# A change to a kernel

A Trainium2 kernel in Tile for eight cores. Each change is traced through the code before it is run; then its result is given, and at the end why.

## The inputs

From the reference program:

~~~python
kernel_name = 'mk_prb_d1_jaxref_r8_1e1753'
~~~

The reference program's inputs, by name, type and shape, before any split over the cores:

~~~text
L0_attn_X: bfloat16 [2, 2048, 128]
L0_attn_Wq: bfloat16 [4, 128, 128]
L0_attn_Wk: bfloat16 [4, 128, 128]
L0_attn_Wv: bfloat16 [4, 128, 128]
L0_attn_Wg: bfloat16 [4, 128, 128]
L0_attn_Wo: bfloat16 [4, 128, 128]
L0_attn_W1: bfloat16 [4, 128, 256]
L0_attn_W2: bfloat16 [4, 256, 128]
L0_attn_ln_scale: bfloat16 [128]
L0_attn_ln_bias: bfloat16 [128]
L0_attn_gn_scale: bfloat16 [4, 128]
L0_attn_gn_bias: bfloat16 [4, 128]
L0_ffn_wg: bfloat16 [128, 8]
L0_ffn_W1: bfloat16 [8, 128, 512]
L0_ffn_b1: bfloat16 [8, 512]
L0_ffn_W2: bfloat16 [8, 512, 128]
L0_ffn_b2: bfloat16 [8, 128]
~~~

## The kernel

This version passes the check below. Parts that the changes do not touch are left out, as marked.

~~~python
import numpy as np
import ml_dtypes
from concourse import mybir
import concourse.bass as bass
F32 = mybir.dt.float32
F16 = mybir.dt.float16
I32 = mybir.dt.int32
BF = mybir.dt.bfloat16
ALU = mybir.AluOpType
ACT = mybir.ActivationFunctionType
AX = mybir.AxisListType
L, D, F, H, DH = 4, 128, 256, 8, 16
E, FE = 8, 512
EPS = 1e-5
CAP = int(4096 / 8 * 1.25) + 1
SLOTS = 128
NB, U = 4, 2
NU = NB // U
MAGIC = float(0x5F3759DF)
def input_shard_spec():
    return {"L0_attn_X": ("core_a", ("core_b", "hbm"), None)}
def _tables():
    f32 = np.float32
    gam = (1.0 - np.exp(np.linspace(np.log(1 / 32), np.log(1 / 64), H, dtype=f32))).astype(np.float64)
    t = np.arange(512, dtype=np.float64)
    gq = np.exp((t[:, None] - 256) * np.log(gam)[None, :])
    gk = np.exp(-(t[:, None] - 256) * np.log(gam)[None, :])
    inv = (1.0 / 10000.0 ** (np.arange(0, DH, 2, dtype=f32) / DH)).astype(f32)
    rot = np.zeros((8, 128, 2, 2, NB, 128), f32)
    for c in range(8):
        pos = (np.arange(512) + 512 * (c % 4)).astype(f32)
        ang = (pos[:, None] * inv[None, :]).astype(f32)
        cs, sn = np.cos(ang), np.sin(ang)
        cc = np.repeat(cs, 2, axis=1)
        sg = np.stack([-sn, sn], axis=-1).reshape(512, DH)
        for i, (g, s) in enumerate(((gq, 1.0), (gk, -1.0))):
            tc_ = (g[:, :, None] * cc[:, None, :]).reshape(NB, 128, D)
            ts_ = (g[:, :, None] * s * sg[:, None, :]).reshape(NB, 128, D)
            rot[c, :, i, 0] = tc_.transpose(1, 0, 2)
# ... lines 40 to 71 left out
def kernel(tc, ins, outs):
# ... lines 73 to 80 left out
    I = {k[3:]: v for k, v in ins.items()}
    V, A, P, T, S = nc.vector, nc.scalar, nc.gpsimd, nc.tensor, nc.sync
    grp = [list(range(8))]
    with tc.sbuf_pool(name="const", bufs=1) as cp, tc.sbuf_pool(name="work", bufs=2) as wp, \
            tc.psum_pool(name="px", bufs=1) as px:
        def mm(o, lhsT, rhs, start, stop=True):
            return T.matmul(o, lhsT=lhsT, rhs=rhs, start=start, stop=stop, skip_group_check=True)
        x = cp.tile([128, NB, D], BF, name="x")
        S.dma_start(out=x[:], in_=I["attn_X"][0].rearrange("(j p) d -> p j d", p=128))
        cb = cp.tile([128, 5, 128], BF, name="cb")
        vecb = cp.tile([128, 2 + 2 * L], BF, name="vecb")
        wqkv = cp.tile([128, L, 384], BF, name="wqkv")
        wg = cp.tile([128, L, D], BF, name="wg")
        wo = cp.tile([128, L, D], BF, name="wo")
        w1 = cp.tile([128, L, F], BF, name="w1")
        w2 = cp.tile([128, L, 2, D], BF, name="w2")
        rot = cp.tile([128, 2, 2, NB, 128], BF, name="rot")
        cf = cp.tile([128, 80], F32, name="cf")
        wgm = cp.tile([128, E], BF, name="wgm")
        sel_t = cp.tile([128, E, 128], BF, name="sel")
        b1_t = cp.tile([128, FE], BF, name="b1r")
        b2_t = cp.tile([128, D], BF, name="b2r")
# ... lines 103 to 106 left out
        w1m = cp.tile([128, E, FE], BF, name="w1m")
        w2m = cp.tile([128, E, 4, D], BF, name="w2m")
        pid = S.partition_id()
        def ld(eng, dst, src):
            eng.dma_start(out=dst, in_=src)
        def ld_l(eng, dst, name, ls):
            eng.dma_start(out=dst, in_=I["attn_" + name][ls].rearrange("l d f -> d l f"))
        dw = cp.tile([128, 8, 128], BF, name="dw")
        l0, l1 = slice(0, 1), slice(1, L)
        ld(A, cb[:], cb_d[:, :, :])
        for i in range(2):
            ld(A, vecb[:, i:i + 1], I["attn_ln_" + ("scale", "bias")[i]][:].rearrange("(p o) -> p o", o=1))
        ld_l(A, wqkv[:, l0, 128:256], "Wk", l0)
        ld_l(S, wqkv[:, l0, 256:384], "Wv", l0)
        ld_l(S, wqkv[:, l0, 0:128], "Wq", l0)
        for i in (1, 0):
            ld(S, rot[:, i], rot_d[bass.ds(pid, 1), :, i].rearrange("o p s j f -> p (o s) j f"))
        ld(S, cf[:], cf_d[bass.ds(pid, 1), :, :].rearrange("o p f -> p (o f)"))
        ld_l(S, wg[:, l0], "Wg", l0)
        ld_l(S, wo[:, l0], "Wo", l0)
        for i in range(2):
            ld(S, vecb[:, 2 + i * L:2 + L + i * L], I["attn_gn_" + ("scale", "bias")[i]][:, :].rearrange("l p -> p l"))
        ld(S, dw[:], dw_d[bass.ds(pid, 1)].rearrange("o p r f -> p (o r) f"))
        ld_l(S, w1[:, l0], "W1", l0)
# ... lines 131 to 142 left out
        def late_loads():
            for g in range(2):
                es = slice(4 * g, 4 * g + 4)
                ld(S, w1m[:, es], I["ffn_W1"][es].rearrange("e d f -> d e f"))
            for g in range(2):
                es = slice(4 * g, 4 * g + 4)
                ld(S, w2m[:, es], I["ffn_W2"][es].rearrange("e (c p) d -> p e c d", c=4))
# ... lines 150 to 152 left out
        LAT = {"PE": 190, "ACT": 170, "DVE": 150, "POOL": 90, "NET": 0, "IN": 0}
        FULL = 0.64
        SELF = {"PE": 0, "ACT": 170, "DVE": 115, "POOL": 90, "NET": 0, "IN": 0}
        class Plan:
            def __init__(self):
                self.ops, self.wr, self.rd, self.alts = [], {}, {}, {}
            def op(self, eng, cost, fn, r=(), w=(), at=None, tail=0, alt=()):
                i = len(self.ops)
                deps = set()
                for t in r:
                    deps.add(self.wr[t])
                for t in w:
                    if t in self.wr:
                        deps.add(self.wr[t])
                    deps.update(self.rd.get(t, ()))
                for t in r:
                    self.rd.setdefault(t, []).append(i)
                for t in w:
                    self.wr[t] = i
                    self.rd[t] = []
                banks = [t for t in (*r, *w) if t == "m" or t[0] in ("w", "bb", "X")]
                self.ops.append([eng, cost, fn, deps - {i}, at, tail, banks])
                if alt:
                    self.alts[i] = [(eng, cost, fn), *alt]
# ... lines 177 to 290 left out
            def emit(self):
                for i in self.order():
                    if self.ops[i][2] is not None:
                        self.ops[i][2]()
        plan = Plan()
        tiles = {}
        def tl(key, shape, dt, bufs=2):
            if key not in tiles:
                nm = "_".join(str(q) for q in (key[0],) + tuple(key[2:]))
                tiles[key] = wp.tile(shape, dt, name=nm, tag=nm, bufs=bufs)
            return tiles[key]
        def op(eng, cost, fn, r=(), w=(), at=None, tail=0, alt=()):
            plan.op(eng, cost, fn, r, w, at, tail, alt)
        def copy_op(n, dst, src, r, w, eng="ACT"):
            ways = [("ACT", act(n), lambda: A.activation(dst(), src, ACT.Copy)), ("DVE", vps(n), lambda: V.tensor_copy(dst(), src))]
            if eng == "DVE":
                ways.reverse()
            op(*ways[0], r=r, w=w, alt=ways[1:])
        def act(n, ptr=0, sb=0):
            return 51 + 0.833 * n + 93 * ptr + 43 * sb
        def vps(n, ptr=0):
            return 68 + 1.04 * n + 60 * ptr
        def vbf(n):
            return 68 + 0.52 * n
        nhalf = cp.tile([128, NB], F32, name="nhalf")
        zz = cp.tile([128, 256], BF, name="zz")
        warm = cp.tile([128, 1], F32, name="warm")
        st = cp.tile([128, NB, 6], F32, name="st0")
        mv = cp.tile([128, NB, 2], F32, name="mv0")
        ve = cp.tile([128, NB], F32, name="ve0")
        r0 = cp.tile([128, NB], F32, name="r0")
        v01 = cp.tile([128, NB], F32, name="v01")
        r01 = cp.tile([128, NB], F32, name="r01")
        xh0 = cp.tile([128, NB, D], BF, name="xh0")
        vec = cp.tile([128, 2 + 2 * L], F32, name="vec")
        lns, lnb = vec[:, 0:1], vec[:, 1:2]
        iota_i = cp.tile([128, E * SLOTS], I32, name="iota_i")
        iota = cp.tile([128, E * SLOTS], F16, name="iota")
        wv = wqkv[:, :, 256:384].rearrange("p l (h v) -> p l h v", h=H)
        vm = cp.tile([128, L, H], F32, name="vm")
        wos = cp.tile([128, L, 2, D], BF, name="wos")
        wsum = cp.tile([128, L, 2], F32, name="wsum")
        wrow = cp.tile([128, L, 4], BF, name="wrow")
        w2s = cp.tile([128, L, 2], F32, name="w2s")
        wot = cp.tile([128, L, 2, D], F32, name="wot")
        xn = cp.tile([128, NB, D], BF, name="xn")
        base = cp.tile([128, NB, D], F32, name="base")
        mean = [cp.tile([128, U], F32, name=f"mean{u}") for u in range(NU)]
        xt = [px.tile([128, U, D], F32, name=f"xres{u}") for u in range(NU)]
        xres = [t[:] for t in xt]
        bb = [px.tile([128, 512], F32, name=f"bb{u}") for u in range(NU)]
        wb = [px.tile([128, 512], F32, name=f"wb{i}") for i in range(3)]
        mb = px.tile([128, 512], F32, name="mb")
        wn = [0]
        W = U * 128
        G = U * H
        def bank():
            wn[0] += 1
            i = wn[0] % 3
            return wb[i], ("w", i)
# ... lines 351 to 353 left out
        def startup():
# ... lines 355 to 360 left out
            op("POOL", 976, lambda: P.tensor_copy(iota[:], iota_i[:]), r=["iota_i"], w=["iota"])
# ... lines 362 to 366 left out
            op("DVE", 71, lambda: V.tensor_scalar(v01[:], mv[:, :, 1], 1.0 + EPS, EPS * EPS, ALU.mult, ALU.add), r=mvs, w=["v01"])
            for u in range(NU):
                js = slice(U * u, U * u + U)
                op("POOL", 664, lambda js=js: P.tensor_tensor(r01[:, js], v01[:, js], nhalf[:, js], ALU.pow), r=["v01", "nhalf"], w=[("r01", u)])
            op("DVE", 71, lambda: V.tensor_scalar(ve[:], mv[:, :, 1], EPS, None, ALU.add), r=mvs, w=["ve"])
            op("POOL", 983, lambda: P.tensor_tensor(r0[:], ve[:], nhalf[:], ALU.pow), r=["ve", "nhalf"], w=["r0"])
            op("DVE", 70, lambda: V.tensor_copy(vec[:, 0:2], vecb[:, 0:2]), r=["ln"], w=["lnv"])
            op("DVE", 71, lambda: V.tensor_scalar(vec[:, 2:2 + L], vecb[:, 2:2 + L], 0.5 * 0.375, None, ALU.mult), r=["gn"], w=["gnv0"])
            op("DVE", 71, lambda: V.tensor_scalar(vec[:, 2 + L:], vecb[:, 2 + L:], 0.5, None, ALU.mult), r=["gn"], w=["gnv1"])
            for j in range(NB):
                op("DVE", 223, lambda j=j: V.tensor_scalar(xh0[:, j], x[:, j], mv[:, j, 0:1], r01[:, j:j + 1], ALU.subtract, ALU.mult),
                   r=[("r01", j // U), ("mv", j)], w=[("xh0", j)])
            for j in range(NB):
                op("DVE", 323, lambda j=j: V.tensor_scalar(xres[j // U][:, j % U], x[:, j], mv[:, j, 0:1], r0[:, j:j + 1], ALU.subtract, ALU.mult),
                   r=["r0"], w=[("X", j // U)])
            for u in range(NU):
                copy_op(256, lambda u=u: xn[:, U * u:U * u + U], xres[u], [("X", u)], [("xn", u)])
        def prep_v(l):
            wvt = "Wv0" if l == 0 else "WL"
            op("DVE", 202, lambda: V.tensor_reduce(vm[:, l], wv[:, l], axis=AX.X, op=ALU.add), r=[wvt], w=[("vm", l)])
            e, n, c = ("DVE", V, 202) if l == 0 else ("POOL", P, 400)
            op(e, 73 if l == 0 else 180, lambda: n.tensor_scalar(vm[:, l], vm[:, l], 1.0 / DH, None, ALU.mult), r=[("vm", l)], w=[("vm", l)])
            op(e, c, lambda: n.tensor_tensor(wv[:, l], wv[:, l], vm[:, l].unsqueeze(2).to_broadcast([128, H, DH]), ALU.subtract), r=[("vm", l), wvt], w=[("wv", l)])
        def prep_o(l):
            wt, w2t = ("Wo", "W2") if l == 0 else ("WL", "WL")
            for k in range(2):
                op("ACT", 390, lambda k=k: A.activation(wot[:, l, k], wo[:, l], ACT.Copy, scale=vec[:, 2 + k * L + l:3 + k * L + l], accum_out=wsum[:, l, k:k + 1]),
                   r=[wt, f"gnv{k}"], w=[("wot", l, k)])
            e, n = ("DVE", V) if l == 0 else ("POOL", P)
            big, small = (335, 70) if l == 0 else (800, 180)
            ts = [("wot", l, 0), ("wot", l, 1)]
            op(e, small, lambda: n.tensor_scalar(wsum[:, l], wsum[:, l], 1.0 / D, None, ALU.mult), r=ts, w=[("wsum", l)])
            op(e, big, lambda: n.tensor_tensor(wos[:, l], wot[:, l], wsum[:, l].unsqueeze(2).to_broadcast([128, 2, D]), ALU.subtract), r=ts + [("wsum", l)], w=[("wos", l)])
            op(e, small, lambda: n.tensor_copy(wrow[:, l, 0:2], wsum[:, l]), r=[("wsum", l)], w=[("wrow", l)])
            if l < L - 1:
                for k in range(2):
                    def f(k=k):
                        wj = wp.tile([128, D], BF, name="wj")
                        A.activation(wj[:], w2[:, l, k], ACT.Copy, accum_out=w2s[:, l, k:k + 1])
                    op("ACT", 293, f, r=[w2t], w=[("w2s", l, k)])
                ts2 = [("w2s", l, 0), ("w2s", l, 1)]
                op(e, small, lambda: n.tensor_scalar(w2s[:, l], w2s[:, l], 1.0 / D, None, ALU.mult), r=ts2, w=[("w2m", l)])
                op(e, big, lambda: n.tensor_tensor(w2[:, l], w2[:, l], w2s[:, l].unsqueeze(2).to_broadcast([128, 2, D]), ALU.subtract), r=[("w2m", l)], w=[("w2c", l)])
                op(e, small, lambda: n.tensor_copy(wrow[:, l, 2:4], w2s[:, l]), r=[("w2m", l), ("wrow", l)], w=[("wrow2", l)])
        def rms(l, u, n):
            X, key = xres[u], (l, u, n)
            ss = ("ss",) + key
            op("DVE", 198, lambda: V.bn_stats(tl(("s6", l, n, u), [128, 6], F32)[:], X[:, 0]), r=[("X", u)], w=[("s6",) + key])
            op("ACT", 251, lambda: A.activation(tl(("sj", l, n, u), [128, D], BF)[:], X[:, 1], ACT.Square, scale=float(D) ** -0.5,
                                                accum_out=tl(("ss", l, n, u), [128, U, 2], F32)[:, 1, 1:2]), r=[("X", u)], w=[ss + (1,)])
            op("DVE", 75, lambda: V.bn_aggr(tl(("ss", l, n, u), [128, U, 2], F32)[:, 0], tiles["s6", l, n, u][:]), r=[("s6",) + key], w=[ss + (0,)])
            op("DVE", 70, lambda: V.tensor_scalar(tl(("v1", l, n, u), [128, U], F32)[:], tiles["ss", l, n, u][:, :, 1], EPS, None, ALU.add), r=[ss + (0,), ss + (1,)], w=[("v1",) + key])
            op("POOL", 664, lambda: P.tensor_tensor(tl(("rr", l, n, u), [128, U], F32)[:], tiles["v1", l, n, u][:], nhalf[:, 0:U], ALU.pow), r=[("v1",) + key], w=[("rr",) + key])
            def xa():
                for i in range(U):
                    A.activation(tl(("xh", l, n, u), [128, U, D], BF)[:, i], X[:, i], ACT.Copy, scale=tiles["rr", l, n, u][:, i:i + 1])
            op("DVE", 335, lambda: V.tensor_tensor(tl(("xh", l, n, u), [128, U, D], BF)[:], X, tiles["rr", l, n, u][:].unsqueeze(2).to_broadcast([128, U, D]), ALU.mult),
               r=[("X", u), ("rr",) + key], w=[("xh",) + key], alt=[("ACT", 502, xa)])
        def transposed(l, u, n, src, rt, tp, tok):
            key = (l, u, n)
            def f():
                tb, xh = tp.bitcast(BF), src()
                for i in range(U):
                    T.transpose(tb[:, 128 * i:128 * i + 128], xh[:, i], ident)
            op("PE", 214, f, r=rt + ["cb"], w=[tok])
            def lt():
                return tl(("lnT", l, n, u), [128, W], BF)[:], tp.bitcast(BF)[:, 0:W]
            def ga():
                t, p = lt()
                A.activation(t, p, ACT.Identity, bias=lnb, scale=lns)
            def gd():
                t, p = lt()
                V.tensor_scalar(t, p, lns, lnb, ALU.mult, ALU.add)
            ways = [("ACT", 451, ga), ("DVE", 319, gd)]
            if u == 1:
                ways.reverse()
            op(*ways[0], r=[tok, "lnv", "table"], w=[("lnT",) + key], alt=ways[1:])
        def rotate(pool, i, l, u, dep):
            js = slice(U * u, U * u + U)
            def fa(n):
                n.tensor_tensor(tl(("ra", l, i, u), [128, U, 128], BF)[:], tiles["qkv", l, u][:, :, 128 * i:128 * i + 128], rot[:, i, 0, js], ALU.mult)
            def fb(n):
                src = tiles["qkv", l, u][:, :, 128 * i:128 * i + 128].rearrange("p j (a s) -> p j a s", s=2)[:, :, :, ::-1]
                n.tensor_tensor(tl(("rb", l, i, u), [128, U, 128], BF)[:].rearrange("p j (a s) -> p (j a) s", s=2), src,
                                rot[:, i, 1, js].rearrange("p j (a s) -> p (j a) s", s=2), ALU.mult)
            after = [("sent", l)] if i == 0 else []
            for nm, f in (("ra", fa), ("rb", fb)):
                ways = [("DVE", 202, lambda f=f: f(V)), ("POOL", 625, lambda f=f: f(P))]
                if pool:
                    ways.reverse()
                op(*ways[0], r=[dep, "rotk" if i == 1 else "rotq"] + after, w=[(nm, i, l, u)], alt=ways[1:] if i == 0 else ())
        def qkv_t(l, u):
            return tl(("qkv", l, u), [128, U, 384], BF)
        def rr_(l, i, u):
            return tiles["ra", l, i, u], tiles["rb", l, i, u]
        def layer_a(l):
            tqs, wvt = [], ("wv", l)
            wk, wq, wgt = ("Wk", "Wq", "Wg") if l == 0 else ("WL",) * 3
            for u in range(NU):
                if l:
                    rms(l, u, 0)
                tqs.append(bank())
            for u in range(NU):
                tq, tok = tqs[u]
                if l == 0:
# ... lines 472 to 476 left out
                def fkv(u=u, kv=kv):
                    for i in range(U):
                        mm(kv[:, i], tiles["lnT", l, 0, u][:, 128 * i:128 * i + 128], wqkv[:, l, 128:384], True)
                op("PE", 430, fkv, r=[("lnT", l, u, 0), wk, wvt], w=[("bb", u)])
                copy_op(256, lambda u=u: qkv_t(l, u)[:, :, 128:256], kv[:, :, 0:128], [("bb", u)], [("k", l, u)])
                rotate(False, 1, l, u, ("k", l, u))
                copy_op(256, lambda u=u: qkv_t(l, u)[:, :, 256:384], kv[:, :, 128:256], [("bb", u)], [("v", l, u)])
                def fq(u=u, tq=tq):
                    for i in range(U):
                        mm(tq[:, 128 * i:128 * i + 128], tiles["lnT", l, 0, u][:, 128 * i:128 * i + 128], wqkv[:, l, 0:128], True)
                op("PE", 214, fq, r=[("lnT", l, u, 0), wq], w=[tok])
                copy_op(256, lambda u=u: qkv_t(l, u)[:, :, 0:128], tq[:, 0:W].rearrange("p (j f) -> p j f", j=U), [tok], [("q", l, u)])
            sp, spt = bank()
            for u in range(NU):
                def fs(u=u):
                    for g in range(4):
                        rows = slice(32 * g, 32 * g + 32)
                        for i in range(U):
                            for a in range(2):
                                mm(sp[rows, 384:416], rr_(l, 1, u)[a][:, i, rows], qkv_t(l, u)[:, i, 256 + 32 * g:288 + 32 * g],
                                   u == 0 and i == 0 and a == 0, u == NU - 1 and i == U - 1 and a == 1)
                op("PE", 150, fs, r=[("ra", 1, l, u), ("rb", 1, l, u), ("v", l, u)], w=[spt])
            op("DVE", 102, lambda: V.tensor_tensor(tl(("se", l), [128, 32], BF)[:], sp[:, 384:416], par32, ALU.mult), r=[spt, "cf"], w=[("se", l)])
            op("POOL", 100, lambda: send(l, 0, exch[l][2][:], tiles["se", l][:], True), r=[("se", l), ("open", l)] + (["cnt_sent"] if l == 1 else []), w=[("sent", l)])
            op("NET", 2300, None, r=[("sent", l)], w=[("ev", l)])
            for u in range(NU):
                rotate(u == 0, 0, l, u, ("q", l, u))
            for b in range(NB - 1):
                def fp(b=b):
                    for g in range(4):
                        rows = slice(32 * g, 32 * g + 32)
                        for i in range(b + 1):
                            for a in range(2):
                                mm(sp[rows, 32 * b:32 * b + 32], rr_(l, 1, i // U)[a][:, i % U, rows], qkv_t(l, i // U)[:, i % U, 256 + 32 * g:288 + 32 * g],
                                   b == 0 and i == 0 and a == 0, i == b and a == 1)
                op("PE", 110 + 30 * b, fp, r=[t for u in range(NU) for t in (("ra", 1, l, u), ("rb", 1, l, u), ("v", l, u))], w=[spt])
            op("DVE", 469, lambda: V.tensor_tensor(tl(("sm", l), [128, NB - 1, 128], BF)[:].rearrange("p b (g f) -> p b g f", g=4),
                                                   sp[:, 0:96].rearrange("p (b f) -> p b f", b=NB - 1).unsqueeze(2).to_broadcast([128, NB - 1, 4, 32]),
                                                   bdm.rearrange("p (g f) -> p g f", g=4).unsqueeze(1).to_broadcast([128, NB - 1, 4, 32]), ALU.mult), r=[spt], w=[("sm", l)])
            for u in (1, 0):
                def ft(i_, c, u=u):
                    for i in range(U):
                        for a in range(2):
                            mm(bb[u][:, c + 128 * i:c + 128 * i + 128], rr_(l, i_, u)[a][:, i], ident, a == 0, a == 1)
                op("PE", 430, lambda ft=ft: ft(1, W), r=[("ra", 1, l, u), ("rb", 1, l, u)], w=[("bb", u)])
                for e in range(2):
                    def ka(u=u, e=e):
                        A.activation(tl(("kT", l, u), [128, 2, W], BF)[:, e], bb[u][:, W:2 * W], ACT.Copy, scale=par[:, e:e + 1])
                    def kd(u=u, e=e):
                        V.tensor_scalar(tl(("kT", l, u), [128, 2, W], BF)[:, e], bb[u][:, W:2 * W], par[:, e:e + 1], None, ALU.mult)
                    ways = [("ACT", 358, ka), ("DVE", 392, kd)]
                    if e == 1:
                        ways.reverse()
                    op(*ways[0], r=[("bb", u), "cf"], w=[(f"kT{e}", l, u)], alt=ways[1:])
                op("PE", 430, lambda ft=ft: ft(0, 0), r=[("ra", 0, l, u), ("rb", 0, l, u)], w=[("bb", u)])
                copy_op(256, lambda u=u: tl(("qT", l, u), [128, W], BF)[:], bb[u][:, 0:W], [("bb", u)], [("qT", l, u)])
            for u in (1, 0):
                for g in range(4):
                    at, tok = (bb[u], ("bb", u)) if g == 0 else bank()
                    rows = slice(32 * g, 32 * g + 32)
                    def fa(u=u, at=at, rows=rows):
                        kT, qT = tiles["kT", l, u], tiles["qT", l, u]
                        for i in range(U):
                            for e in range(2):
                                c = 256 * i + 128 * e
                                mm(at[:, c:c + 128], kT[rows, e, 128 * i:128 * i + 128], qT[rows, 128 * i:128 * i + 128], True)
                    op("PE", 115, fa, r=[("kT0", l, u), ("kT1", l, u), ("qT", l, u)], w=[tok], tail=300)
                    av = at[:].rearrange("p (a n) -> p a n", n=128)
                    am = ("am", l, g, u)
                    if (g + u) % 2 == 0:
                        op("DVE", 602, lambda am=am, av=av: V.tensor_tensor(tl(am, [128, 2 * U, 128], BF)[:], av, tri.unsqueeze(1).to_broadcast([128, 2 * U, 128]), ALU.mult), r=[tok], w=[am])
                    else:
                        ar = ("ar", l, g, u)
                        op("ACT", 478, lambda ar=ar, av=av: A.activation(tl(ar, [128, 2 * U, 128], BF)[:], av, ACT.Copy), r=[tok], w=[ar])
                        op("POOL", 579, lambda am=am, ar=ar: P.affine_select(tl(am, [128, 2 * U, 128], BF)[:], tiles[ar][:], pattern=[[0, 2 * U], [1, 128]],
                                                                            compare_op=ALU.is_ge, fill=0.0, base=0, channel_multiplier=-1), r=[ar], w=[am])
            for u in (1, 0):
                def fav(u=u, g0=0, g1=2):
                    y = bb[u]
                    for i in range(U):
                        j = U * u + i
                        if g0 == 0:
                            if j:
                                mm(y[:, 128 * i:128 * i + 128], tiles["qT", l, u][:, 128 * i:128 * i + 128], tiles["sm", l][:, j - 1], i == 0, False)
                            else:
                                mm(y[:, 0:16], tiles["am", l, 0, 0][:, 0], qkv_t(l, 0)[:, 0, 256:272], True, False)
                    for g in range(g0, g1):
                        for i in range(U):
                            for e in range(2):
                                h = 2 * g + e
                                if u == 0 and i == 0 and h == 0:
                                    continue
                                mm(y[:, 128 * i + 16 * h:128 * i + 16 * h + 16], tiles["am", l, g, u][:, 2 * i + e], qkv_t(l, u)[:, i, 256 + 16 * h:272 + 16 * h], False, False)
                op("PE", 430, lambda fav=fav: fav(), r=[("am", l, g, u) for g in range(2)] + [("sm", l), ("qT", l, u), ("v", l, u)], w=[("bb", u)])
                op("PE", 220, lambda fav=fav: fav(g0=2, g1=4), r=[("am", l, g, u) for g in range(2, 4)] + [("v", l, u)], w=[("bb", u)])
            for u in range(NU):
                gp, tok = bank()
                op("PE", 213, lambda u=u, gp=gp: mm(gp[:, 0:W], wg[:, l], tiles["lnT", l, 0, u][:], True), r=[("lnT", l, u, 0), wgt], w=[tok])
                op("ACT", 264, lambda u=u, gp=gp: A.activation(tl(("th", l, u), [128, W], BF)[:], gp[:, 0:W], ACT.Tanh, scale=0.5), r=[tok, "table"], w=[("th", l, u)])
                op("DVE", 335, lambda u=u, gp=gp: V.scalar_tensor_tensor(tl(("gT", l, u), [128, W], BF)[:], tiles["th", l, u][:], 1.0, gp[:, 0:W], ALU.add, ALU.mult),
                   r=[tok, ("th", l, u)], w=[("gT", l, u)])
        def layer_b(l):
            w1t = "W1" if l == 0 else "WL"
            s0p, tok = bank()
            def f0():
                for r in range(8):
                    mm(s0p[:, 0:32], dw[:, r], exch[l][2][:, r], r == 0, r == 7)
            op("PE", 230, f0, r=[("ev", l), "dw"], w=[tok])
            op("DVE", 202, lambda: V.tensor_tensor(tl(("s0", l), [128, 128], BF)[:].rearrange("p (g f) -> p g f", g=4), s0p[:, 0:32].unsqueeze(1).to_broadcast([128, 4, 32]),
                                                   bdm.rearrange("p (g f) -> p g f", g=4), ALU.mult), r=[tok], w=[("s0", l)])
            if l < L - 1:
                op("POOL", 60, lambda: open_exchange(l + 1), r=[("ev", l), ("sent", l)], w=[("open", l + 1)])
            for u in range(NU):
                y, X, bt, xt_ = bb[u], xres[u], ("bb", u), ("X", u)
                k = (l, u)
                def fy(u=u, y=y):
                    for i in range(U):
                        sl = slice(128 * i, 128 * i + 128)
                        mm(y[:, sl], tiles["qT", l, u][:, sl], tiles["s0", l][:], False)
                op("PE", 214, fy, r=[("s0", l), ("qT", l, u)], w=[bt])
                op("ACT", 264, lambda u=u, y=y: A.activation(tl(("sq", l, u), [128, W], F32)[:], y[:, 0:W], ACT.Square), r=[bt], w=[("sq",) + k])
                def tn(nm, u=u):
                    return tl((nm, l, u), [128, G], F32)
                op("DVE", 335, lambda u=u, tn=tn: V.tensor_reduce(tn("gv")[:], tiles["sq", l, u][:].rearrange("p (a v) -> p a v", v=DH), axis=AX.X, op=ALU.add), r=[("sq",) + k], w=[("gv",) + k])
                op("DVE", 77, lambda tn=tn: V.tensor_scalar(tn("gv")[:], tn("gv")[:], 1.0 / DH, EPS, ALU.mult, ALU.add), r=[("gv",) + k], w=[("gv",) + k])
                op("DVE", 77, lambda tn=tn: V.tensor_scalar(tn("gy")[:].bitcast(I32), tn("gv")[:].bitcast(I32), -0.5, MAGIC, ALU.mult, ALU.add), r=[("gv",) + k], w=[("gy",) + k])
                op("DVE", 85, lambda tn=tn: V.tensor_tensor(tn("gt")[:], tn("gy")[:], tn("gy")[:], ALU.mult), r=[("gy",) + k], w=[("gt",) + k])
                op("DVE", 85, lambda tn=tn: V.tensor_tensor(tn("gt")[:], tn("gt")[:], tn("gv")[:], ALU.mult), r=[("gt",) + k], w=[("gt",) + k])
                op("DVE", 85, lambda tn=tn: V.scalar_tensor_tensor(tn("gt")[:], tn("gt")[:], -10.0 / 3.0, tn("gt")[:], ALU.add, ALU.mult), r=[("gt",) + k], w=[("gt",) + k])
                op("DVE", 85, lambda tn=tn: V.scalar_tensor_tensor(tn("gy")[:], tn("gt")[:], 5.0, tn("gy")[:], ALU.add, ALU.mult), r=[("gt",) + k], w=[("gy",) + k])
                op("DVE", 335, lambda u=u, y=y, tn=tn: V.tensor_tensor(tl(("yn", l, u), [128, W], BF)[:].rearrange("p (a v) -> p a v", v=DH),
                                                                      y[:, 0:W].rearrange("p (a v) -> p a v", v=DH), tn("gy")[:].unsqueeze(2).to_broadcast([128, G, DH]), ALU.mult),
                   r=[bt, ("gy",) + k], w=[("yn",) + k])
                ytp = y[:, 256:384].bitcast(BF)
                def fx(u=u, ytp=ytp):
                    for i in range(U):
                        T.transpose(ytp[:, 128 * i:128 * i + 128], tiles["yn", l, u][:, 128 * i:128 * i + 128], ident)
                op("PE", 214, fx, r=[("yn",) + k], w=[bt])
                def fo(nm, c, u=u, X=X):
                    for i in range(U):
                        mm(X[:, i], tiles[nm, l, u][:, 128 * i:128 * i + 128], wos[:, l, c], False, c == 0)
                op("PE", 214, lambda fo=fo: fo("gT", 1), r=[("gT",) + k, ("wos", l)], w=[xt_])
                op("DVE", 202, lambda u=u, ytp=ytp: V.tensor_tensor(tl(("yg", l, u), [128, W], BF)[:], ytp[:, 0:W], tiles["gT", l, u][:], ALU.mult), r=[bt, ("gT",) + k], w=[("yg",) + k])
                op("PE", 214, lambda fo=fo: fo("yg", 0), r=[("yg",) + k, ("wos", l)], w=[xt_])
                if l == L - 1:
                    op("PE", 120, lambda u=u: mean_mm(l, u), r=[("yg",) + k, ("gT",) + k, ("wrow", l)], w=["m"])
                    op("DVE", 71, lambda u=u: V.tensor_tensor(mean[u][:], mean[u][:], mb[:, 0:U], ALU.add), r=["m", ("mean", u)], w=[("mean", u)])
                    js = slice(U * u, U * u + U)
                    op("DVE", 335, lambda u=u, js=js: V.tensor_tensor(base[:, js], base[:, js], mean[u][:].unsqueeze(2).to_broadcast([128, U, D]), ALU.add),
                       r=[("mean", u), "base"], w=[("base", u)])
            for u in range(NU):
                rms(l, u, 1)
            for u in range(NU):
                y, X, bt, xt_ = bb[u], xres[u], ("bb", u), ("X", u)
                k = (l, u)
                transposed(l, u, 1, (lambda u=u: tiles["xh", l, 1, u]), [("xh", l, u, 1)], y[:, 384:512], bt)
                hb, ht = bank()
                for c, hp, tok in ((0, y, bt), (1, hb, ht)):
                    op("PE", 213, lambda u=u, c=c, hp=hp: mm(hp[:, 0:W], w1[:, l, 128 * c:128 * c + 128], tiles["lnT", l, 1, u][:], True), r=[("lnT", l, u, 1), w1t], w=[tok])
                for c, hp, tok in ((0, y, bt), (1, hb, ht)):
                    first = l == 2 and u == 0 and c == 0
                    op("ACT", 264 + (1283 if first else 0), lambda u=u, c=c, hp=hp: A.activation(tl(("hT", l, u), [128, 2, W], BF)[:, c], hp[:, 0:W], ACT.Gelu_apprx_tanh),
                       r=[tok, "gelu" if l == 2 else "table"], w=[("hT", c) + k])
                def f2(c, u=u, X=X):
                    for i in range(U):
                        mm(X[:, i], tiles["hT", l, u][:, c, 128 * i:128 * i + 128], w2[:, l, c], False, c == 1)
                for c in range(2):
                    op("PE", 213, lambda f2=f2, c=c: f2(c), r=[("hT", c) + k] + ([("w2c", l)] if l < L - 1 else ["WL"]), w=[xt_])
                if l < L - 1:
                    op("PE", 220, lambda u=u: mean_mm(l, u), r=[("yg",) + k, ("gT",) + k, ("hT", 0) + k, ("hT", 1) + k, ("wrow", l), ("wrow2", l)], w=["m"])
                    if l == 0:
                        op("DVE", 70, lambda u=u: V.tensor_copy(mean[u][:], mb[:, 0:U]), r=["m"], w=[("mean", u)])
                    else:
                        op("DVE", 71, lambda u=u: V.tensor_tensor(mean[u][:], mean[u][:], mb[:, 0:U], ALU.add), r=["m", ("mean", u)], w=[("mean", u)])
        def mean_mm(l, u):
            gT, yg = tiles["gT", l, u], tiles["yg", l, u]
            for i in range(U):
                sl = slice(128 * i, 128 * i + 128)
                mm(mb[:, i:i + 1], gT[:, sl], wrow[:, l, 1:2], i == 0, False)
                mm(mb[:, i:i + 1], yg[:, sl], wrow[:, l, 0:1], False, False)
                if l < L - 1:
                    for c in range(2):
                        mm(mb[:, i:i + 1], tiles["hT", l, u][:, c, sl], wrow[:, l, 2 + c:3 + c], False, c == 1)
        cnt = cp.tile([128, E], F32, name="cnt")
        cnts = cp.tile([128, 8, E], F32, name="cnts")
        gate = cp.tile([128, NB], F32, name="gate")
        oh = cp.tile([128, NB, E], BF, name="oh")
        ok = cp.tile([128, NB], F32, name="ok")
        ovi = cp.tile([128, 1], I32, name="ovi")
        ovm = cp.tile([128, 1], F32, name="ovm")
        slot = cp.tile([128, NB], F32, name="slot")
        hi = cp.tile([128, NB], BF, name="hi")
        lo = cp.tile([128, NB], BF, name="lo")
        rk = cp.tile([128, NB], F32, name="rk")
        cw = cp.tile([128, NB], F32, name="cw")
        sb = cp.tile([128, NB], F32, name="sb")
        mx = cp.tile([128, NB], F32, name="mx")
        mk_ = cp.tile([128, NB], F32, name="mk_")
        sme = cp.tile([128, NB], F32, name="sme")
        off = cp.tile([128, E], F32, name="off")
        cs = cp.tile([128, E], F32, name="cs")
        big = {n: cp.tile([128, NB, E], F32, name=n) for n in ("lgs", "tz", "key", "den", "cums", "se1", "se2")}
        lgs, tz, key, den, cums, se1, se2 = (big[n] for n in ("lgs", "tz", "key", "den", "cums", "se1", "se2"))
        xT = cp.tile([128, 512], BF, name="xT")
        srow = cp.tile([128, 512], F16, name="srow")
        pm = cp.tile([128, NB, E * SLOTS], BF, name="pm")
        xg = cp.tile([128, E * SLOTS], BF, name="xg")
        pt = cp.tile([128, E, 512], BF, name="pt")
        ys = cp.tile([128, E, D], BF, name="ys")
        hsg = cp.tile([128, E, 512], BF, name="hsg")
        def bc(a):
            return a[:].unsqueeze(2).to_broadcast([128, NB, E])
        def bj(a):
            return a.unsqueeze(1).to_broadcast([128, NB, E])
        def moe_route():
            def v(cost, r, w, fn):
                op("DVE", cost, fn, r=r, w=w)
            def p(cost, r, w, fn):
                op("POOL", cost, fn, r=r, w=w)
            def ftr():
                for j in range(NB):
                    T.transpose(mb[:].bitcast(BF)[:, 128 * j:128 * j + 128], x[:, j], ident)
            op("PE", 430, ftr, r=["x", "cb"], w=["m"])
            copy_op(512, lambda: xT[:], mb[:].bitcast(BF)[:, 0:512], ["m"], ["xT"])
            def flg():
                for j in range(NB):
                    mm(mb[:, 8 * j:8 * j + 8], xT[:, 128 * j:128 * j + 128], wgm[:], j == 0)
                mm(mb[:, 32:40], ones, wgm[:], False)
# ... lines 705 to 717 left out
            def fcum():
                for j in range(NB):
                    mm(mb[:, 8 * j:8 * j + 8], tri, oh[:, j], j == 0, j == 0)
                    for i in range(j):
                        mm(mb[:, 8 * j:8 * j + 8], ones, oh[:, i], False, i == j - 1)
                for i in range(NB):
                    mm(mb[:, 32:40], ones, oh[:, i], False, i == 3)
# ... lines 725 to 727 left out
            v(73, ["m"], ["cnt"], lambda: V.tensor_copy(cnt[:], mb[:, 32:40]))
            op("POOL", 100, lambda: send(1, 1, cnts[:], cnt[:], False), r=["cnt", ("open", 1)], w=["cnt_sent"])
            op("NET", 2300, None, r=["cnt_sent"], w=["cnts"])
            v(102, ["m", "oh"], ["cums"], lambda: V.tensor_tensor(cums[:], mb[:, 0:32].rearrange("p (j e) -> p j e", j=NB), oh[:], ALU.mult))
# ... lines 732 to 748 left out
                op("DVE", 396, lambda j=j: V.tensor_scalar(pm[:, j], iota[:], slot[:, j:j + 1], None, ALU.is_equal), r=["slot", "iota"], w=[("pm", j)])
# ... lines 750 to 753 left out
            def fsr():
                for j in range(NB):
                    sl = slice(128 * j, 128 * j + 128)
                    mm(mb[:, sl], hi[:, j:j + 1].to_broadcast([128, 128]), ident, j == 0, False)
                    mm(mb[:, sl], lo[:, j:j + 1].to_broadcast([128, 128]), ident, False)
# ... lines 759 to 761 left out
                op("DVE", 263, lambda e=e: V.tensor_scalar(pt[:, e], srow[:], pcol[:, e:e + 1], None, ALU.is_equal), r=["srow", "cf"], w=[("pt", e)])
        def moe_experts():
            for e in range(E):
                def fb(e=e):
                    for c in range(4):
                        mm(mb[:, 128 * c:128 * c + 128], b1_t[:, 128 * c:128 * c + 128], sel_t[:, e], c == 0, False)
                op("PE", 430, fb, r=["bs"], w=["m"])
                def fh(e=e):
                    for c in range(4):
                        mm(mb[:, 128 * c:128 * c + 128], w1m[:, e, 128 * c:128 * c + 128], xg[:, 128 * e:128 * e + 128], False)
                op("PE", 430, fh, r=["WM", "held", ("xg", e // 4)], w=["m"])
                op("ACT", 478 + (1283 if e == 0 else 0), lambda e=e: A.activation(hsg[:, e], mb[:], ACT.Gelu), r=["m"] + [("hT", c, 1, u) for c in range(2) for u in range(2)], w=[("hs", e)])
            op("POOL", 550, lambda: P.tensor_copy(base[:], x[:]), r=["x", "held"], w=["base"])
        def moe_over():
            mo, tok = bank()
            op("PE", 300, lambda: overflow(mo), r=[("hs", e) for e in range(E)] + ["gate", "ovi", "ok", "oh", "bs", "WM"], w=["gelu", "m", tok, "base"])
        def moe_combine():
            for q in range(4):
                for e in (2 * q, 2 * q + 1):
                    def fy(e=e):
                        yq = mb[:, 128 * (e % 2):128 * (e % 2) + 128]
                        mm(yq, sel_t[:, e], b2_t[:], e % 2 == 0, False)
                        for c in range(4):
                            mm(yq, hsg[:, e, 128 * c:128 * c + 128], w2m[:, e, c], False, c == 3)
                    op("PE", 535, fy, r=[("hs", e), "WM", "bs"], w=["m"])
                copy_op(256, lambda q=q: ys[:, 2 * q:2 * q + 2].rearrange("p e d -> p (e d)"), mb[:, 0:256], ["m"], [("ys", q)])
            for j in range(NB):
                for h in range(2):
                    def fm(j=j, h=h):
                        for e in range(4 * h, 4 * h + 4):
                            mm(mb[:, 128 * j:128 * j + 128], pt[:, e, 128 * j:128 * j + 128], ys[:, e], j == 0 and e == 0, e == 7)
                    op("PE", 430, fm, r=[("pt", e) for e in range(E)] + [("ys", q) for q in range(4)], w=["m"])
            for j in range(NB):
                op("DVE", 263, lambda j=j: V.scalar_tensor_tensor(base[:, j], mb[:, 128 * j:128 * j + 128], gate[:, j:j + 1], base[:, j], ALU.mult, ALU.add), r=["m", "gate"], w=["base"])
        def moe_gate():
            def v(cost, r, w, fn):
                op("DVE", cost, fn, r=r, w=w)
            v(135, ["cnts", "cf"], ["cna"], lambda: V.tensor_tensor(cnts[:], cnts[:], prior.unsqueeze(2).to_broadcast([128, 8, E]), ALU.mult))
            v(135, ["cna"], ["off"], lambda: V.tensor_reduce(off[:], cnts[:].rearrange("p r e -> p e r"), axis=AX.X, op=ALU.add))
            v(102, ["off", "oh"], ["se2"], lambda: V.tensor_tensor(se2[:], oh[:], bj(off[:]), ALU.mult))
            v(102, ["se2"], ["ga"], lambda: V.tensor_reduce(gate[:], se2[:], axis=AX.X, op=ALU.add))
            v(73, ["ga", "rk"], ["gb"], lambda: V.tensor_tensor(gate[:], gate[:], rk[:], ALU.add))
            v(73, ["gb", "cw"], ["gate"], lambda: V.scalar_tensor_tensor(gate[:], gate[:], float(CAP), cw[:], ALU.is_lt, ALU.mult))
        def overflow(mo):
            ovr = nc.values_load(ovi[0:1, 0:1], min_val=0, max_val=512)
            with tc.If(ovr > SLOTS):
                mbf = mb[:].bitcast(BF)
                ohv = wp.tile([128, NB, E], BF, name="ohv", bufs=1)
                nok = wp.tile([128, NB], F32, name="nok", bufs=1)
                V.tensor_scalar(nok[:], ok[:], -1.0, 1.0, ALU.mult, ALU.add)
                V.tensor_tensor(ohv[:], oh[:], nok[:].unsqueeze(2).to_broadcast([128, NB, E]), ALU.mult)
                for j in range(NB):
                    T.transpose(mbf[:, 128 * j:128 * j + 128], xn[:, j], ident)
                    T.transpose(mbf[0:8, 512 + 128 * j:640 + 128 * j], ohv[:, j], ident)
                xnT = wp.tile([128, 512], BF, name="xnT", bufs=1)
                V.tensor_copy(xnT[:], mbf[:, 0:512])
                ohT = wp.tile([8, 512], BF, name="ohT", bufs=1)
                V.tensor_copy(ohT[:], mbf[0:8, 512:1024])
                for e in range(E):
                    mm(mb[:], sel[:, e], ohT[:], True)
                    xm = wp.tile([128, 512], BF, name="xm", bufs=1)
                    V.tensor_tensor(xm[:], xnT[:], mb[:], ALU.mult)
                    b1e = wp.tile([8, FE], BF, name="b1e", bufs=1)
                    V.tensor_scalar(b1e[:], b1r[:], sel[:, e, 0:1], None, ALU.mult)
                    for c in range(4):
                        mm(mb[:], b1e[:, 128 * c:128 * c + 128], ohT[:], True, False)
                        mm(mb[:], w1m[:, e, 128 * c:128 * c + 128], xm[:], False)
                        hs = wp.tile([128, 512], BF, name="hs", bufs=2)
                        A.activation(hs[:], mb[:], ACT.Gelu)
                        mm(mo[:], w2m[:, e, c], hs[:], e == 0 and c == 0, False)
                mm(mo[:], b2r, ohT[:], False)
                mos = wp.tile([128, 512], BF, name="mos", bufs=1)
                V.tensor_copy(mos[:], mo[:])
                for j in range(NB):
                    T.transpose(mbf[:, 128 * j:128 * j + 128], mos[:, 128 * j:128 * j + 128], ident)
                for j in range(NB):
                    V.scalar_tensor_tensor(base[:, j], mbf[:, 128 * j:128 * j + 128], gate[:, j:j + 1], base[:, j], ALU.mult, ALU.add)
        exch = {}
        def open_exchange(l):
            ev = cp.tile([128, 8, 32], BF, name=f"ev{l}")
            cm = tc.collective(replica_groups=grp, shared_outs=[ev[:]] + ([cnts[:]] if l == 1 else []), sems=2 if l == 1 else 1)
            exch[l] = (cm, cm.__enter__(), ev)
        def send(l, i, dst, src, last):
            cc = exch[l][1]
            inc = cc.remote_dma_broadcast_einops(dst, src, remote_sem=cc.sems[i], repeat="R p f -> S p R f")
            cc.wait_inc(cc.sems[i], inc, acquire=[dst])
            if last:
                exch[l][0].__exit__(None, None, None)
        ET = mybir.EngineType
        with tc.manual_schedule(engines={ET.PE, ET.Activation, ET.DVE, ET.Pool}):
            startup()
            op("POOL", 60, lambda: open_exchange(0), w=[("open", 0)], at=5000)
            prep_v(0)
            prep_o(0)
            layer_a(0)
            def hold():
                P.memset(w1m[:, :, 0:1], 0.0)
                P.memset(w2m[:, :, 0, 0:1], 0.0)
                late_loads()
            op("POOL", 120, hold, r=[("sent", 0)], w=["held"])
            layer_b(0)
            prep_v(1)
            prep_o(1)
            moe_route()
            layer_a(1)
            layer_b(1)
            prep_v(2)
            prep_o(2)
            moe_gate()
            moe_gather()
            moe_experts()
            layer_a(2)
            moe_over()
            layer_b(2)
            prep_v(3)
            prep_o(3)
            moe_combine()
            layer_a(3)
            layer_b(3)
            allf = cp.tile([128, 8, 512], BF, name="allf")
            fo = cp.tile([128, 512], BF, name="fo")
            ov = out[:, :, :].flatten().rearrange("(r p f) -> p r f", r=8, p=128)
            for u in range(NU):
                op("DVE", 335, lambda u=u: V.tensor_tensor(tl(("fin", 0, u), [128, U, D], BF)[:], xres[u], base[:, U * u:U * u + U], ALU.add), r=[("X", u), ("base", u)], w=[("fin", u)])
                pb, tok = bank()
                def fp(u=u, pb=pb):
                    for i in range(U):
                        rows = slice(32 * (U * u + i), 32 * (U * u + i) + 32)
                        for q in range(4):
                            mm(pb[rows, 128 * q:128 * q + 128], perm[:, 32 * q:32 * q + 32], tiles["fin", 0, u][:, i], True)
                op("PE", 430, fp, r=[("fin", u)], w=[tok])
                ps = slice(64 * u, 64 * u + 64)
                for q in range(2):
                    copy_op(256, lambda ps=ps, q=q: fo[ps, 256 * q:256 * q + 256], pb[ps, 256 * q:256 * q + 256], [tok], [("fo", u, q)], ("ACT", "DVE")[q])
            plan.emit()
            cm = tc.collective(replica_groups=grp, shared_outs=[allf[:]], sems=1)
            cc = cm.__enter__()
            inc = cc.remote_dma_broadcast_einops(allf[:], fo[:], remote_sem=cc.sems[0], repeat="R p f -> S p R f")
            cc.wait_inc(cc.sems[0], inc, acquire=[allf[:]])
            cm.__exit__(None, None, None)
            S.dma_start(out=ov[:, 0:4], in_=allf[:, 0:4])
            S.dma_start(out=ov[:, 4:8], in_=allf[:, 4:8])
~~~

## The check

Each version is built for the chip and then run in the instruction-level simulator with its race detector on. The run must end, and the outputs must be finite and agree with the reference within bounds. A version can fail by a data race, a semaphore race, a deadlock, NaN or inf, wrong values, a read of memory that it has not written, or a refusal by the build. The simulator fills memory that was never written with NaN and refuses most reads of bytes that still belong to an earlier tile. Tile gives a tile its slot at its first write; tiles of one tag take their slots in the order in which the code first writes them, while other ready work may be reordered; a deadlock over slots is found when the kernel is built.

## Change 1, to the kernel above

~~~diff
--- before.py
+++ after.py
@@ -2,6 +2,7 @@
 import ml_dtypes
 from concourse import mybir
 import concourse.bass as bass
+from concourse.libnrt import get_dma_mask_from_physical, logical_to_physical_core_id
 F32 = mybir.dt.float32
 F16 = mybir.dt.float16
 I32 = mybir.dt.int32
@@ -501,6 +502,12 @@
             op("NET", 2300, None, r=[("sent", l)], w=[("ev", l)])
             for u in range(NU):
                 rotate(u == 0, 0, l, u, ("q", l, u))
+            for u in range(NU):
+                gp, tok = bank()
+                op("PE", 213, lambda u=u, gp=gp: mm(gp[:, 0:W], wg[:, l], tiles["lnT", l, 0, u][:], True), r=[("lnT", l, u, 0), wgt], w=[tok])
+                op("ACT", 264, lambda u=u, gp=gp: A.activation(tl(("th", l, u), [128, W], BF)[:], gp[:, 0:W], ACT.Tanh, scale=0.5), r=[tok, "table"], w=[("th", l, u)])
+                op("DVE", 335, lambda u=u, gp=gp: V.scalar_tensor_tensor(tl(("gT", l, u), [128, W], BF)[:], tiles["th", l, u][:], 1.0, gp[:, 0:W], ALU.add, ALU.mult),
+                   r=[tok, ("th", l, u)], w=[("gT", l, u)])
             for b in range(NB - 1):
                 def fp(b=b):
                     for g in range(4):
@@ -569,12 +576,6 @@
                                 mm(y[:, 128 * i + 16 * h:128 * i + 16 * h + 16], tiles["am", l, g, u][:, 2 * i + e], qkv_t(l, u)[:, i, 256 + 16 * h:272 + 16 * h], False, False)
                 op("PE", 430, lambda fav=fav: fav(), r=[("am", l, g, u) for g in range(2)] + [("sm", l), ("qT", l, u), ("v", l, u)], w=[("bb", u)])
                 op("PE", 220, lambda fav=fav: fav(g0=2, g1=4), r=[("am", l, g, u) for g in range(2, 4)] + [("v", l, u)], w=[("bb", u)])
-            for u in range(NU):
-                gp, tok = bank()
-                op("PE", 213, lambda u=u, gp=gp: mm(gp[:, 0:W], wg[:, l], tiles["lnT", l, 0, u][:], True), r=[("lnT", l, u, 0), wgt], w=[tok])
-                op("ACT", 264, lambda u=u, gp=gp: A.activation(tl(("th", l, u), [128, W], BF)[:], gp[:, 0:W], ACT.Tanh, scale=0.5), r=[tok, "table"], w=[("th", l, u)])
-                op("DVE", 335, lambda u=u, gp=gp: V.scalar_tensor_tensor(tl(("gT", l, u), [128, W], BF)[:], tiles["th", l, u][:], 1.0, gp[:, 0:W], ALU.add, ALU.mult),
-                   r=[tok, ("th", l, u)], w=[("gT", l, u)])
         def layer_b(l):
             w1t = "W1" if l == 0 else "WL"
             s0p, tok = bank()
@@ -894,10 +895,16 @@
                 for q in range(2):
                     copy_op(256, lambda ps=ps, q=q: fo[ps, 256 * q:256 * q + 256], pb[ps, 256 * q:256 * q + 256], [tok], [("fo", u, q)], ("ACT", "DVE")[q])
             plan.emit()
-            cm = tc.collective(replica_groups=grp, shared_outs=[allf[:]], sems=1)
-            cc = cm.__enter__()
-            inc = cc.remote_dma_broadcast_einops(allf[:], fo[:], remote_sem=cc.sems[0], repeat="R p f -> S p R f")
-            cc.wait_inc(cc.sems[0], inc, acquire=[allf[:]])
-            cm.__exit__(None, None, None)
-            S.dma_start(out=ov[:, 0:4], in_=allf[:, 0:4])
+            with tc.collective(replica_groups=grp, shared_outs=[allf[:]], sems=1) as cc:
+                for arm in tc.SwitchCoreId(engines=[ET.Pool], n=128):
+                    me = arm.logical % 8
+                    phys = [logical_to_physical_core_id(arm.logical - me + r, node_id_4=0, trn_type="TRN2") for r in range(8)]
+                    masks = [get_dma_mask_from_physical(p, phys[0]) for p in phys]
+                    if me:
+                        cc.remote_dma(allf[:, me], fo[:], remote_sem=cc.sems[0], pid=phys[0] % 8, routing_id=arm.pa.rid, dma_engine_mask=masks[me])
+                    else:
+                        cc.wait_entry_barrier(synchronizes=[allf[:]])
+                        cc.wait_inc(cc.sems[0], sum(m.bit_count() for m in masks[1:]), acquire=[allf[:]])
+            S.dma_start(out=ov[:, 0:1], in_=fo[:].unsqueeze(1))
+            S.dma_start(out=ov[:, 1:4], in_=allf[:, 1:4])
             S.dma_start(out=ov[:, 4:8], in_=allf[:, 4:8])
~~~

### Trace

1. Hunks in order.
 - Import: two names from `concourse.libnrt`, used only in the last hunk.
 - `layer_a`, added block: the gate loop (`gp`, `th`, `gT`) now stands after the query rotation and before the prefix matmuls `fp`. It touches two `wb` banks, the tags `th_0`, `th_1`, `gT_0`, `gT_1`, and PE, ACT and DVE.
 - `layer_a`, removed block: the same loop leaves the end of the function.
 - Tail: the broadcast of `fo` into every core's `allf` becomes sends into core 0, inside a switch over core ids on Pool. The output DMAs become `ov[:, 0:1]` from `fo`, and `ov[:, 1:4]` and `ov[:, 4:8]` from `allf`.

2. Does the moved gate loop overwrite the bank of `sp` while it is in use? `bank()` steps through `wb[0..2]`. Say `sp` gets index i. The gates then get i+1 and i+2, so neither touches `sp`. `fp` writes `sp[rows, 32*b:...]` in bank i afterwards. The matmul start of a gate clears written-bits only in its own 2 KiB bank, as the Trainium skill's PSUM page states for a first matmul. The prefix accumulation in `sp` therefore keeps its bits.

3. Next users of the banks. In attention, u=1 g=0 uses `bb[1]`. The g=1 call now gets i, g=2 gets i+1, g=3 gets i+2; then u=0 repeats i, i+1, i+2. Before the change g=1 had i+1. The g=1 write to bank i has `w=[tok]` with tok equal to `spt`. `Plan.op` adds `self.wr[t]` and all of `self.rd.get(t, ())`, so the write depends on the DVE read that makes `sm` and on the last `fp`. The g=2 write depends on the tanh and the `scalar_tensor_tensor` of gate u=0 through the same table, and g=3 on those of u=1. The bank tokens order all of these.

4. Bank count per layer: the same calls are made in a different order, two for the gates either way, so `wn[0]` on entering `layer_b` has the same value. `s0p` keeps its index. In `layer_b` its predecessor on the bank is recorded under the token as well.

5. Are the gate's inputs written earlier? `lnT` for (l, u, 0) is a read token of the earlier `fkv`, so it is registered. `wgt` is `Wg` or `WL`, defined at the top of `layer_a`. "table" was already read by `transposed`. Python closures bind `u` and `gp` as defaults. Nothing is undefined at the new position.

6. Slots of `gT_u`: the name drops l and there are two slots, so layer 2 reuses layer 0's slot. Can layer 2's write wait on a reader that stands behind it? The last reader of layer 0 is `mean_mm(0, u)`, writing "m". `moe_route` writes "m" next, leading to `cnt_sent`, which layer 1's state send reads. Layer 1's `s0` needs that send, and layer 2's `lnT` needs X after layer 1. Hence `mean_mm(0, u)` precedes layer 2's `gT` by dependencies. For layer 3, `mean_mm(1, u)` precedes the experts on "m", then `moe_over`, whose "gelu" token gates layer 2's `hT`. That chain also holds. `order` is left out, but any order that respects these edges suffices.

7. Neighbours on ACT, DVE and PE: the gate adds no new instruction, only a different place. The DVE op reads one PSUM tensor, `gp`, and one SBUF tensor, `th`, within the limit of one PSUM input. Both start at partition 0.

8. Tail, core 0. `me = arm.logical % 8` gives 0, so the arm waits for the entry barrier and then for `sum(m.bit_count() for m in masks[1:])`. The senders are me = 1..7, each with `dma_engine_mask=masks[me]`. If one increment arrives per masked engine, the total is the sum of seven bit counts, which agrees. The Trainium skill does not give the count for this masked call. Each sender writes `allf[:, me]`, a separate 512-column bf16 block, so senders do not overlap. Core 0 then stores `fo` into block 0 and `allf[:, 1:8]` into the rest. Block 0 of `allf` stays unwritten on core 0, and `ov[:, 0:1]` from `fo` takes its place. Core 0's output is covered.

9. Tail, a middle core, me = 3. `phys` is eight ids beginning with the group's core 0. The arm issues `cc.remote_dma(allf[:, me], fo[:], ..., pid=phys[0] % 8, ...)`. The destination is core 0's memory, so core 3's own `allf` receives nothing. The `else` arm is not taken, so there is no wait either. The same holds for me = 1 and me = 7.

10. What do cores 1..7 do after the switch? The output DMAs lie outside it and outside any condition: `S.dma_start(out=ov[:, 1:4], in_=allf[:, 1:4])` and `S.dma_start(out=ov[:, 4:8], in_=allf[:, 4:8])` run on every core. Which writes reach those bytes on core 3? `allf` is allocated as a fresh `cp` tile with one slot. The only previous writer was the broadcast, which wrote all eight blocks on all eight cores, and that call is deleted. No memset or DMA replaces it. Listing `allf` in `shared_outs` names a destination; the printed code puts no data there on core 3. So blocks 1..7 on cores 1..7 are read without ever having been written. They hold the simulator's NaN fill, which is copied into `out`.

11. Also on core 3, `ov[:, 0:1]` receives its own `fo`, where block 0 of the result belongs to core 0. That would be a wrong value even without the unwritten blocks. Only a check that looks at core 0 alone would overlook both; the printed lines show no such restriction.

12. Weighing. The gate move is covered by the tokens `spt`, `tok` and `lnT`. The mask count on core 0 balances if each masked engine posts once. The unwritten `allf` on seven cores is certain on every schedule, and the read comes before the NaN or the wrong block 0 could be compared in an output. The forecast is a read of never-written memory, with a non-finite output as its next symptom. Some chance of passing remains if only core 0's output is judged.

Verdict before the run: it reads memory that it has not written, or goes out of bounds (chance of passing: 36 in 100).

### Result

The version read memory that it had not written, or went out of bounds.

~~~text
concourse.bass_interp.WorkerFailure: Worker process crashed during simulation: 2 (exit code 1), 4 (exit code 1), 5 (exit code 1), 7 (exit code 1)
Worker 2 raised RuntimeError: Attempt to read data for sbuf tensor allf_218 (id: 78) accessed memory that's uninitialized
(The other workers' errors are in this exception's `raised`, and on stderr.)
~~~

## Trying a fix

Step 10 of the trace found this fault. The message's allf_218 is the tile named `allf`, and its Worker 2 is core 1, with me = 1; cores 3, 4 and 6 crashed too. Each runs the unconditional stores from `allf`, though every `cc.remote_dma` targets core 0. The stores belong to core 0 alone.

~~~diff
--- before.py
+++ after.py
@@ -906,5 +906,7 @@
                         cc.wait_entry_barrier(synchronizes=[allf[:]])
                         cc.wait_inc(cc.sems[0], sum(m.bit_count() for m in masks[1:]), acquire=[allf[:]])
-            S.dma_start(out=ov[:, 0:1], in_=fo[:].unsqueeze(1))
-            S.dma_start(out=ov[:, 1:4], in_=allf[:, 1:4])
-            S.dma_start(out=ov[:, 4:8], in_=allf[:, 4:8])
+            for arm in tc.SwitchCoreId(engines=[ET.Pool], n=128):
+                if arm.logical % 8 == 0:
+                    P.dma_start(out=ov[:, 0:1], in_=fo[:].unsqueeze(1))
+                    P.dma_start(out=ov[:, 1:4], in_=allf[:, 1:4])
+                    P.dma_start(out=ov[:, 4:8], in_=allf[:, 4:8])
~~~

Only core 0, which receives blocks 1 to 7 and announces their count, still reads `allf`; the others send and store nothing, so the unwritten read is gone. The gather stays as the change made it. The main risk is a check that also compares `out` on cores 1 to 7, where nothing is now stored. The masked count was never reached by the failed run and may hide a second fault; a switch with empty arms is a smaller risk. Chance of passing: 55 in 100.

The patched version passed the check.

The pass confirms that confining the stores to core 0 removes the unwritten read, and that the check accepts cores 1 to 7 storing nothing to `out`; the patched version was not run on a chip. It cures the fault and keeps the gather, but leaves `out` unwritten on seven cores, which had no right result under the change either, and moves the stores to Pool. The other cores still send `fo`; they only store nothing. The message does not show whether core 0 reached its count, so "was never reached by the failed run" is unsupported.

## Why change 1 failed

By the check's stated rule, a core may read only bytes that were written in its own memory. A send names its destination on another core, and listing `allf` in `shared_outs` writes nothing. Before the change, the broadcast filled all eight blocks on all eight cores, so stores outside any condition were safe.

On a chip the sending cores would store leftover bytes, while core 0, which receives seven sends, would not be touched by them.

The trace in hindsight. The forecast was right, and step 10 decided it.

Step 8 is false in "the arm waits for the entry barrier and then for" the sum: `wait_inc` executes nothing by default, and later accesses of `allf` wait for the count.

Step 9 is false in "there is no wait either": the join pads the other arms, so a later read of `allf` waits there for the largest announced total, though no data arrives.

Step 10 is false in "which is copied into `out`": the read itself was refused.

Step 11 is false in "Only a check that looks at core 0 alone would overlook both", and step 12 in the chance of passing that it leaves for such a check: the simulator refuses the unwritten read on whichever core makes it, before any output is compared.

The bank indices of steps 2 and 3 and the slot chain of step 6 recount correctly. The patched version passes with nothing stored to `out` on cores 1 to 7, so the check does not need the result there. Step 8's count per mask bit rested on a condition, and the patched version passed with it.

To carry over. When an all-to-all broadcast becomes sends to one core, check every access of the destination buffer that still runs on all cores, and find who writes those bytes on the cores that only send.
